# A change to a kernel

A Trainium2 kernel in Tile for eight cores. Each change is traced through the code before it is run; then its result is given, and at the end why.

## The inputs

From the reference program:

~~~python
kernel_name = 'mk_cond_seq_d2_seqx_r4_c72371'
~~~

The reference program's inputs, by name, type and shape, before any split over the cores:

~~~text
x: bfloat16 [8, 256, 256]
cond_2048: bfloat16 [8, 512]
mask_BxSx1_fk1: bfloat16 [8, 256, 1]
L0_cond_ln_g: bfloat16 [256]
L0_cond_ln_b: bfloat16 [256]
L0_cond_ada_w: bfloat16 [768, 512]
L0_cond_ada_b: bfloat16 [768]
L0_cond_in_proj_w: bfloat16 [1024, 256]
L0_cond_conv_w: bfloat16 [512, 4]
L0_cond_conv_b: bfloat16 [512]
L0_cond_x_proj_w: bfloat16 [96, 512]
L0_cond_dt_proj_w: bfloat16 [512, 64]
L0_cond_dt_proj_b: bfloat16 [512]
L0_cond_A_log: bfloat16 [512, 16]
L0_cond_D_param: bfloat16 [512]
L0_cond_out_proj_w: bfloat16 [256, 512]
L1_cond_ln_w: bfloat16 [256]
L1_cond_ln_b: bfloat16 [256]
L1_cond_Wq: bfloat16 [256, 256]
L1_cond_bq: bfloat16 [256]
L1_cond_Wk: bfloat16 [256, 256]
L1_cond_bk: bfloat16 [256]
L1_cond_Wv: bfloat16 [256, 256]
L1_cond_bv: bfloat16 [256]
L1_cond_W_emb: bfloat16 [512, 512]
L1_cond_b_emb: bfloat16 [512]
L1_cond_ln2_w: bfloat16 [256]
L1_cond_ln2_b: bfloat16 [256]
L1_cond_W_out: bfloat16 [256, 256]
L1_cond_b_out: bfloat16 [256]
~~~

## The kernel

This version passes the check below.

~~~python
import numpy as np
import concourse.bass as bass
import concourse.tile as tile
from concourse import mybir
from concourse.libnrt import (
    TRN2_NUM_CORES_PER_NODE,
    PhysicalAddress,
    get_dma_mask_from_physical,
    logical_to_physical_core_id,
)
F32 = mybir.dt.float32
BF = mybir.dt.bfloat16
AF = mybir.ActivationFunctionType
OP = mybir.AluOpType
AX = mybir.AxisListType
PS = bass.MemoryType.PSUM
ET = mybir.EngineType
NODE = TRN2_NUM_CORES_PER_NODE
ENGINES = 8
ALL = ("core_a", "core_b", "hbm")
def input_shard_spec():
    return {
        "x": (ALL, None, None),
        "cond_2048": (ALL, None),
        "mask_BxSx1_fk1": (ALL, None, None),
    }
def kernel(tc, ins, outs):
    nc = tc.nc
    with (
        tc.tile_pool(name="const", bufs=1) as cp,
        tc.tile_pool(name="wk", bufs=2) as wk,
        tc.tile_pool(name="dram", bufs=1, space=bass.MemoryType.DRAM) as dp,
    ):
        with tc.manual_schedule(engines={ET.PE, ET.Activation, ET.DVE, ET.Pool, ET.SP}):
            mine, every = body(tc, ins, cp, wk, dp)
        gather(tc, outs[0], mine, every)
def routes(node_id_4):
    phys = [logical_to_physical_core_id(lg, node_id_4, trn_type="TRN2") for lg in range(NODE)]
    table = {}
    for lg, ps in enumerate(phys):
        pd = phys[lg - lg % 8]
        legal = get_dma_mask_from_physical(ps, pd)
        engines = [e for e in range(16) if legal >> e & 1][:ENGINES]
        assert len(engines) == ENGINES
        pa = PhysicalAddress.from_phys(pd)
        table[ps] = (lg % 8, pa.pnc, pa.rid, sum(1 << e for e in engines))
    return table
def gather(tc, out, mine, every):
    nc = tc.nc
    orr = out.rearrange("b (c p) d -> c p b d", p=128)
    n = NODE if routes(0) == routes(1) else 2 * NODE
    with tc.collective(replica_groups=[list(range(8))], shared_outs=[e[:] for e in every], sems=2) as cc:
        for arm in tc.SwitchCoreId([ET.Pool, ET.SP], n=n):
            rank, pnc, rid, mask = routes(arm.node_id_4 & 1)[arm.pa.phys]
            for c in range(2):
                cc.remote_dma(every[c][:, rank, :], mine[c][:], remote_sem=cc.sems[c], pid=pnc, routing_id=rid, dma_engine_mask=mask)
            if rank == 0:
                for c in range(2):
                    cc.wait_inc(cc.sems[c], 8 * ENGINES, acquire=[every[c][:]])
                    nc.sync.dma_start(out=orr[c], in_=every[c][:])
def body(tc, ins, cp, wk, dp):
    nc = tc.nc
    pe, act, dve, pool, sp = nc.tensor, nc.scalar, nc.vector, nc.gpsimd, nc.sync
    x = ins["x"]
    cond = ins["cond_2048"]
    mask = ins["mask_BxSx1_fk1"]
    L0 = {k[len("L0_cond_"):]: v for k, v in ins.items() if k.startswith("L0_cond_")}
    L1 = {k[len("L1_cond_"):]: v for k, v in ins.items() if k.startswith("L1_cond_")}
    blk_np = np.kron(np.eye(4, dtype=np.float32), np.ones((32, 32), np.float32))
    hd_np = np.kron(np.eye(4, dtype=np.float32), np.ones((32, 1), np.float32))
    aff_np = np.zeros((128, 4), np.float32)
    aff_np[0] = (0.0, 1.0, 0, 0)
    aff_np[1] = (-1.0, 999424.0, 0, 0)
    aff_np[2] = (-1.0, 576.0, 0, 0)
    const_d = nc.inline_tensor(np.concatenate([blk_np, hd_np, aff_np], axis=1))
    act.preload_act_table_set("silu_and_others")
    warm = cp.tile([128, 512], BF, name="warm")
    dve.memset(warm[:], 0.0)
    ones_f = cp.tile([128, 128], BF, name="ones_f")
    dve.memset(ones_f[:], 1.0)
    ident = cp.tile([128, 128], BF, name="ident")
    pool.affine_select(out=ident[:], in_=ones_f[:], pattern=[[-1, 128]], base=0, channel_multiplier=1, compare_op=OP.is_equal, fill=0.0)
    x_sb = cp.tile([128, 2, 256], BF, name="x_sb")
    xr = x[0].rearrange("(c p) d -> p c d", p=128)
    sp.dma_start(out=x_sb[:], in_=xr)
    cbc = cp.tile([128, 512], BF, name="cbc")
    act.dma_start(out=cbc[:], in_=cond[0].partition_broadcast(128))
    ada_w = cp.tile([128, 6, 512], BF, name="ada_w")
    adr = L0["ada_w"].rearrange("(k p) c -> p k c", p=128)
    sp.dma_start(out=ada_w[:, 2:4, :], in_=adr[:, 2:4, :])
    rowsA = cp.tile([10, 128], BF, name="rowsA")
    rowsC = cp.tile([8, 128], BF, name="rowsC")
    rowsB = cp.tile([18, 128], BF, name="rowsB")
    def prow(t, src, off, k, eng):
        eng.dma_start(out=t[off : off + k, :], in_=src.rearrange("(k p) -> k p", p=128))
    win = cp.tile([128, 8, 256], BF, name="win")
    winr = L0["in_proj_w"].rearrange("(k p) d -> p k d", p=128)
    prow(rowsA, L0["ada_b"], 0, 6, act)
    sp.dma_start(out=ada_w[:, 0:2, :], in_=adr[:, 0:2, :])
    sp.dma_start(out=win[:, 0:4, :], in_=winr[:, 0:4, :])
    prow(rowsA, L0["ln_g"], 6, 2, act)
    prow(rowsA, L0["ln_b"], 8, 2, act)
    prow(rowsC, L0["conv_b"], 0, 4, pool)
    prow(rowsC, cond[0], 4, 4, pool)
    conv_w = cp.tile([128, 4, 4], BF, name="conv_w")
    sp.dma_start(out=conv_w[:], in_=L0["conv_w"].rearrange("(k p) c -> p k c", p=128))
    sp.dma_start(out=win[:, 4:8, :], in_=winr[:, 4:8, :])
    xpw = cp.tile([96, 512], BF, name="xpw")
    sp.dma_start(out=xpw[:], in_=L0["x_proj_w"][:, :])
    dpw = cp.tile([128, 4, 64], BF, name="dpw")
    sp.dma_start(out=dpw[:], in_=L0["dt_proj_w"].rearrange("(k p) r -> p k r", p=128))
    dpT = cp.tile([65, 512], BF, name="dpT")
    sp.dma_start(out=dpT[64:65, :], in_=L0["dt_proj_b"].rearrange("(o n) -> o n", o=1))
    alog = cp.tile([128, 4, 16], BF, name="alog")
    sp.dma_start(out=alog[:], in_=L0["A_log"].rearrange("(k p) n -> p k n", p=128))
    sp.dma_start(out=ada_w[:, 4:6, :], in_=adr[:, 4:6, :])
    dprm_b = cp.tile([128, 4], BF, name="dprm_b")
    sp.dma_start(out=dprm_b[:], in_=L0["D_param"].rearrange("(k p) -> p k", p=128))
    wout = cp.tile([128, 2, 512], BF, name="wout")
    sp.dma_start(out=wout[:], in_=L0["out_proj_w"].rearrange("(k p) d -> p k d", p=128))
    wemb = cp.tile([128, 4, 512], BF, name="wemb")
    every = [cp.tile([128, 8, 256], BF, name=f"every{c}") for c in range(2)]
    neghalf = cp.tile([128, 2], F32, name="neghalf")
    pool.memset(neghalf[:], -0.5)
    a_t = [cp.tile([128, 16, 256], F32, name=f"a{i}") for i in range(2)]
    for t in a_t:
        dve.memset(t[:, :, 0:1], 0.0)
    xin = cp.tile([128, 4, 259], BF, name="xin")
    dve.memset(xin[:, :, 0:3], 0.0)
    va = cp.tile([128, 2, 2, 129], BF, name="va")
    pool.memset(va[:, :, :, 128:129], 1.0)
    ones_p = cp.tile([128, 256], BF, name="ones_p")
    kq3 = cp.tile([128, 256], BF, name="kq3")
    kb3 = cp.tile([128, 256], BF, name="kb3")
    bq = cp.tile([128, 256], BF, name="bq")
    bv = cp.tile([128, 256], BF, name="bv")
    bo = cp.tile([128, 256], BF, name="bo")
    xdbl = cp.tile([65, 256], BF, name="xdbl")
    dve.memset(xdbl[64:65, :], 1.0)
    for t in (ones_p, kq3, kb3, bq, bv, bo):
        dve.memset(t[:], 0.0)
    dve.memset(ones_p[0:1, :], 1.0)
    dve.memset(kq3[0:1, :], 1.0)
    dve.memset(kb3[0:3, :], 1.0)
    eps = cp.tile([128, 1], F32, name="eps")
    pool.memset(eps[:], 1e-5)
    pro = tc.tile_pool(name="pro", bufs=7, space=PS)
    pp = pro.__enter__()
    prw = tc.tile_pool(name="prw", bufs=1, space=PS)
    pw = prw.__enter__()
    wps = pw.tile([128, 512], F32, name="wps")
    def warmup(n, t=None, w=512):
        for _ in range(n):
            pe.matmul((wps if t is None else t)[:, 0:w], lhsT=warm[:, 0:128], rhs=warm[:, 0:w], start=True, stop=True)
    warmup(9)
    sc = cp.tile([128, 512], BF, name="sc")
    act.activation(out=sc[:], in_=cbc[:], func=AF.Silu)
    ada = cp.tile([128, 6], F32, name="ada")
    junk = cp.tile([128, 512], BF, name="junk")
    junk2 = cp.tile([128, 512], BF, name="junk2")
    def ada_mm(k):
        dve.scalar_tensor_tensor(out=junk[:], in0=ada_w[:, k, :], scalar=1.0, in1=sc[:], op0=OP.mult, op1=OP.mult, accum_out=ada[:, k : k + 1])
    def ln_stats(src, mv, c):
        st = wk.tile([128, 6], F32, tag="bnst", name="bnst")
        dve.bn_stats(out=st[:], in_=src)
        dve.bn_aggr(out=mv[:, c, :], in_=st[:])
    mv0 = cp.tile([128, 2, 2], F32, name="mv0")
    rs0 = cp.tile([128, 2], F32, name="rs0")
    for c in range(2):
        ln_stats(x_sb[:, c, :], mv0, c)
    pool.tensor_scalar(out=rs0[:], in0=mv0[:, :, 1], scalar1=1e-5, scalar2=1.0, op0=OP.add, op1=OP.mult)
    pool.tensor_tensor(out=rs0[:], in0=rs0[:], in1=neghalf[:], op=OP.pow)
    junk3 = [cp.tile([128, 512], BF, name=f"junk3{i}") for i in range(3)]
    pool.tensor_tensor(out=junk3[0][:], in0=ada_w[:, 1, :], in1=sc[:], op=OP.mult)
    cdiag = cp.tile([128, 16, 128], BF, name="cdiag")
    cwf = conv_w[:].rearrange("p k c -> p (k c)")
    for g in range(2):
        pool.affine_select(out=cdiag[:, g * 8 : g * 8 + 8, :], in_=cwf[:, g * 8 : g * 8 + 8].rearrange("p (n o) -> p n o", o=1).broadcast_to([128, 8, 128]), pattern=[[0, 8], [-1, 128]], base=0, channel_multiplier=1, compare_op=OP.is_equal, fill=0.0)
    for i, k in enumerate((4, 5)):
        pool.tensor_tensor(out=junk3[1 + i][:], in0=ada_w[:, k, :], in1=sc[:], op=OP.mult)
    ddiag = cp.tile([128, 4, 128], BF, name="ddiag")
    pool.affine_select(out=ddiag[:], in_=dprm_b[:].rearrange("p (n o) -> p n o", o=1).broadcast_to([128, 4, 128]), pattern=[[0, 4], [-1, 128]], base=0, channel_multiplier=1, compare_op=OP.is_equal, fill=0.0)
    cen = cp.tile([128, 2, 256], BF, name="cen")
    pool.memset(cen[:], -1.0 / 256)
    pool.affine_select(out=cen[:], in_=cen[:], pattern=[[128, 2], [-1, 256]], base=0, channel_multiplier=1, compare_op=OP.not_equal, fill=255.0 / 256)
    avg = cp.tile([128, 128], BF, name="avg")
    pool.memset(avg[:], 1.0 / 256)
    l1bz = cp.tile([128, 2, 128], BF, name="l1bz")
    pool.memset(l1bz[:], 0.0)
    blk = cp.tile([128, 128], BF, name="blk")
    xT = cp.tile([128, 2, 256], BF, name="xT")
    woTc = cp.tile([128, 4, 256], BF, name="woTc")
    pk_ps = pp.tile([128, 10], BF, tag="p", name="pk_ps")
    cols = cp.tile([128, 10], F32, name="cols")
    ada_b, ln_g, ln_b = cols[:, 0:6], cols[:, 6:8], cols[:, 8:10]
    colsC = cp.tile([128, 8], F32, name="colsC")
    conv_b, ccol = colsC[:, 0:4], colsC[:, 4:8]
    xn = cp.tile([128, 2, 256], BF, name="xn")
    xnT = [cp.tile([128, 256], BF, name=f"xnT{dk}") for dk in range(2)]
    winT = cp.tile([128, 2, 1024], BF, name="winT")
    xpT = cp.tile([128, 4, 96], BF, name="xpT")
    s1 = cp.tile([128, 2], F32, name="s1")
    b1 = cp.tile([128, 2], F32, name="b1")
    sg = cp.tile([128, 2], F32, name="sg")
    tb = cp.tile([128, 2], F32, name="tb")
    m2 = cp.tile([128, 2], F32, name="m2")
    ada_mm(2)
    ada_mm(3)
    for c in range(2):
        dve.tensor_scalar(out=xn[:, c, :], in0=x_sb[:, c, :], scalar1=mv0[:, c, 0:1], scalar2=rs0[:, c : c + 1], op0=OP.subtract, op1=OP.mult)
    ada_mm(0)
    pe.transpose(pk_ps[:], rowsA[:], ident[0:10, 0:10])
    tpx = []
    for dk in range(2):
        t = pp.tile([128, 512], BF, tag="p", name="tpx")
        for e in range(4):
            pe.transpose(t[:, e * 128 : (e + 1) * 128], win[:, e, dk * 128 : (dk + 1) * 128], ident[:])
        tpx.append(t)
    warmup(3)
    xnT_ps = []
    for dk in range(2):
        t = pp.tile([128, 256], BF, tag="p", name="xnT_ps")
        for c in range(2):
            pe.transpose(t[:, c * 128 : (c + 1) * 128], xn[:, c, dk * 128 : (dk + 1) * 128], ident[:])
        xnT_ps.append(t)
    pc_ps = pp.tile([128, 8], BF, tag="p", name="pc_ps")
    pe.transpose(pc_ps[:], rowsC[:], ident[0:8, 0:8])
    tpz = []
    for dk in range(2):
        t = pp.tile([128, 512], BF, tag="p", name="tpz")
        for e in range(4):
            pe.transpose(t[:, e * 128 : (e + 1) * 128], win[:, 4 + e, dk * 128 : (dk + 1) * 128], ident[:])
        tpz.append(t)
    warmup(2)
    dve.tensor_copy(cols[:], pk_ps[:])
    dve.tensor_mul(s1[:], ada[:, 2:4], ln_g)
    dve.scalar_tensor_tensor(out=sg[:], in0=ada_b[:, 2:4], scalar=1.0, in1=ln_g, op0=OP.add, op1=OP.mult)
    dve.tensor_mul(m2[:], ada[:, 2:4], ln_b)
    dve.scalar_tensor_tensor(out=tb[:], in0=ada_b[:, 2:4], scalar=1.0, in1=ln_b, op0=OP.add, op1=OP.mult)
    dve.tensor_add(s1[:], s1[:], sg[:])
    dve.tensor_add(m2[:], m2[:], ada_b[:, 0:2])
    dve.tensor_add(tb[:], tb[:], m2[:])
    act.activation(out=winT[:, 0, 0:512], in_=tpx[0][:], func=AF.Copy)
    act.activation(out=junk3[0][:], in_=junk3[0][:], func=AF.Copy, accum_out=ada[:, 1:2])
    act.activation(out=winT[:, 1, 0:512], in_=tpx[1][:], func=AF.Copy)
    dve.tensor_add(b1[:], tb[:], ada[:, 0:2])
    act.activation(out=xnT[0][:], in_=xnT_ps[0][:], func=AF.Identity, scale=s1[:, 0:1], bias=b1[:, 0:1])
    dve.tensor_scalar(out=xnT[1][:], in0=xnT_ps[1][:], scalar1=s1[:, 1:2], scalar2=b1[:, 1:2], op0=OP.mult, op1=OP.add)
    dve.tensor_copy(winT[:, 0, 512:1024], tpz[0][:])
    act.activation(out=winT[:, 1, 512:1024], in_=tpz[1][:], func=AF.Copy)
    p_x = []
    for g in range(2):
        p = pp.tile([128, 2, 256], F32, tag="p", name="p_x")
        for i in range(2):
            e = g * 2 + i
            for dk in range(2):
                pe.matmul(p[:, i, :], lhsT=winT[:, dk, e * 128 : (e + 1) * 128], rhs=xnT[dk][:], start=(dk == 0), stop=(dk == 1))
        p_x.append(p)
    dve.tensor_copy(xin[:, 0:2, 3:259], p_x[0][:])
    dve.tensor_copy(xin[:, 2:4, 3:259], p_x[1][:])
    dve.tensor_copy(colsC[:], pc_ps[:])
    u = cp.tile([128, 4, 256], BF, name="u")
    zs = cp.tile([128, 4, 256], BF, name="zs")
    def conv(k):
        p = pp.tile([128, 256], F32, tag="p", name="p_c")
        for j in range(4):
            pe.matmul(p[:], lhsT=cdiag[:, k * 4 + j, :], rhs=xin[:, k, j : j + 256], start=(j == 0), stop=(j == 3))
        act.activation(out=u[:, k, :], in_=p[:], func=AF.Silu, bias=conv_b[:, k : k + 1])
    def zproj(g):
        p = pp.tile([128, 2, 256], F32, tag="p", name="p_z")
        for i in range(2):
            e = g * 2 + i
            for dk in range(2):
                pe.matmul(p[:, i, :], lhsT=winT[:, dk, 512 + e * 128 : 512 + (e + 1) * 128], rhs=xnT[dk][:], start=(dk == 0), stop=(dk == 1))
        act.activation(out=zs[:, g * 2 : g * 2 + 2, :], in_=p[:], func=AF.Silu)
    tpxp = pp.tile([128, 4, 96], BF, tag="p", name="tp_xp")
    for k in range(4):
        pe.transpose(tpxp[:, k, :], xpw[:, k * 128 : (k + 1) * 128], ident[0:96, 0:96])
    tpdp = pp.tile([64, 512], BF, tag="p", name="tp_dp")
    for k in range(4):
        pe.transpose(tpdp[:, k * 128 : (k + 1) * 128], dpw[:, k, :], ident[:])
    zproj(0)
    zproj(1)
    scol = cp.tile([128, 4], BF, name="scol")
    act.activation(out=scol[:], in_=ccol, func=AF.Silu)
    dve.tensor_copy(xpT[:], tpxp[:])
    dve.tensor_copy(dpT[0:64, :], tpdp[:])
    for k in range(4):
        conv(k)
    p_xd = pp.tile([96, 256], F32, tag="p", name="p_xd")
    for k in range(4):
        pe.matmul(p_xd[:], lhsT=xpT[:, k, :], rhs=u[:, k, :], start=(k == 0), stop=(k == 3))
    p_bt = pp.tile([128, 2, 16], F32, tag="p", name="p_bt")
    for c in range(2):
        for k in range(4):
            pe.matmul(p_bt[:, c, :], lhsT=u[:, k, c * 128 : (c + 1) * 128], rhs=xpT[:, k, 64:80], start=(k == 0), stop=(k == 3))
    act.preload_act_table_set("natural_log_exp_and_others")
    dve.tensor_copy(xdbl[0:64, :], p_xd[0:64, :])
    bt = cp.tile([128, 2, 16], F32, name="bt")
    dve.tensor_copy(bt[:], p_bt[:])
    cT = cp.tile([96, 256], BF, name="cT")
    acol = cp.tile([128, 4, 16], F32, name="acol")
    dt = cp.tile([128, 4, 256], F32, name="dt")
    dtu = cp.tile([128, 4, 256], BF, name="dtu")
    dtuT = cp.tile([128, 2, 512], BF, name="dtuT")
    bd = cp.tile([128, 2, 16, 128], BF, name="bd")
    pdt = {}
    def dt_mm(k):
        p = pp.tile([128, 256], F32, tag="p", name="p_dt0") if k == 0 else pg.tile([128, 256], F32, tag="g", name="p_dt")
        pe.matmul(p[:], lhsT=dpT[:, k * 128 : (k + 1) * 128], rhs=xdbl[:], start=True, stop=True)
        pdt[k] = p
    tsp = {}
    def dt_abs(k, on_dve=False):
        t1 = wk.tile([128, 256], F32, tag="sp1", name="sp1")
        if on_dve:
            dve.tensor_scalar_min(t1[:], pdt[k][:], 40.0)
        else:
            act.activation(out=t1[:], in_=pdt[k][:], func=AF.Abs)
        tsp[k] = t1
    def dt_act(k):
        t1 = tsp[k]
        act.activation(out=t1[:], in_=t1[:], func=AF.Exp, scale=-1.0)
        act.activation(out=t1[:], in_=t1[:], func=AF.Ln, bias=1.0)
    def dt_fin(k):
        dve.scalar_tensor_tensor(out=dt[:, k, :], in0=pdt[k][:], scalar=0.0, in1=tsp[k][:], op0=OP.max, op1=OP.add)
    def dtu_mul(k, eng):
        eng.tensor_tensor(out=dtu[:, k, :], in0=dt[:, k, :], in1=u[:, k, :], op=OP.mult)
    def dtu_T(k, evict):
        tp = pg.tile([128, 2, 128], BF, tag="g", name="tp_dtu")
        for c in range(2):
            pe.transpose(tp[:, c, :], dtu[:, k, c * 128 : (c + 1) * 128], ident[:])
        evict(dtuT[:, :, k * 128 : (k + 1) * 128], tp[:])
    def bd_piece(n0, n):
        for c in range(2):
            pool.affine_select(out=bd[:, c, n0 : n0 + n, :], in_=bt[:, c, n0 : n0 + n].rearrange("p (n o) -> p n o", o=1).broadcast_to([128, n, 128]), pattern=[[0, n], [-1, 128]], base=0, channel_multiplier=1, compare_op=OP.is_equal, fill=0.0)
    def exps(k, ns):
        for n in ns:
            act.activation(out=a_t[k % 2][:, n, 1:256], in_=dt[:, k, 1:256], func=AF.Exp, scale=acol[:, k, n : n + 1])
    dt_mm(0)
    dt_abs(0, True)
    dve.tensor_copy(cT[64:96, :], p_xd[64:96, :])
    cdr = dp.tile([16, 256], BF, name="cdr")
    sp.dma_start(out=cdr[:], in_=cT[80:96, :])
    crep = cp.tile([128, 16, 256], BF, name="crep")
    for g in range(4):
        sp.dma_start(out=crep[:, g * 4 : g * 4 + 4, :], in_=cdr[g * 4 : g * 4 + 4, :].partition_broadcast(128))
    sp.dma_start(out=wemb[:], in_=L1["W_emb"].rearrange("(k p) d -> p k d", p=128))
    const_f = cp.tile([128, 136], F32, name="const_f")
    sp.dma_start(out=const_f[:], in_=const_d[:, :])
    prow(rowsB, L1["ln_w"], 0, 2, sp)
    prow(rowsB, L1["ln_b"], 2, 2, sp)
    prow(rowsB, L1["ln2_w"], 4, 2, sp)
    prow(rowsB, L1["ln2_b"], 6, 2, sp)
    prow(rowsB, mask[0].rearrange("t o -> (t o)"), 8, 2, sp)
    prow(rowsB, L1["b_emb"], 10, 4, sp)
    sp.dma_start(out=kb3[0:1, :], in_=L1["bk"].rearrange("(o n) -> o n", o=1))
    for r in range(1, 3):
        sp.dma_start(out=kq3[r : r + 1, :], in_=mask[0].rearrange("t o -> o t"))
    for t, nm in ((bq, "bq"), (bv, "bv"), (bo, "b_out")):
        sp.dma_start(out=t[0:1, :], in_=L1[nm].rearrange("(o n) -> o n", o=1))
    w1 = {}
    for nm in ("Wk", "Wq", "Wv", "W_out"):
        w1[nm] = cp.tile([128, 2, 256], BF, name=nm)
        sp.dma_start(out=w1[nm][:], in_=L1[nm].rearrange("(k p) d -> p k d", p=128))
    act.activation(out=tsp[0][:], in_=tsp[0][:], func=AF.Exp)
    act.activation(out=acol[:], in_=alog[:], func=AF.Exp)
    act.activation(out=tsp[0][:], in_=tsp[0][:], func=AF.Ln, bias=1.0)
    for n in range(2):
        for c in range(2):
            dve.tensor_scalar_mul(bd[:, c, n, :], ident[:], bt[:, c, n : n + 1])
    dve.tensor_scalar_mul(acol[:], acol[:], -1.0)
    dve.tensor_tensor(out=dt[:, 0, :], in0=pdt[0][:], in1=tsp[0][:], op=OP.max)
    prw.__exit__(None, None, None)
    pro.__exit__(None, None, None)
    pgm = tc.tile_pool(name="pg", bufs=3, space=PS, reuse_waits="tile")
    pg = pgm.__enter__()
    pym = tc.tile_pool(name="py", bufs=1, space=PS, reuse_waits="tile")
    py = pym.__enter__()
    pbm = tc.tile_pool(name="pb", bufs=2, space=PS, reuse_waits="tile")
    pb = pbm.__enter__()
    wq = py.tile([128, 256], F32, tag="y", name="wq")
    warmup(6, wq, 256)
    dt_mm(1)
    dt_abs(1)
    bd_piece(2, 2)
    for g in range(1, 4):
        bd_piece(g * 4, 4)
    exps(0, range(0, 6))
    warmup(4, wq, 256)
    dtu_mul(0, dve)
    dtu_T(0, dve.tensor_copy)
    dt_act(1)
    exps(0, range(6, 16))
    yg = cp.tile([128, 4, 256], BF, name="yg")
    h_t = [cp.tile([128, 16, 256], BF, name=f"h{i}") for i in range(2)]
    hc_t = [cp.tile([128, 16, 256], BF, name=f"hc{i}") for i in range(2)]
    woT = cp.tile([128, 4, 256], BF, name="woT")
    wog = cp.tile([128, 2, 512], BF, name="wog")
    ypd = {}
    S = {}
    def b_mm(k, g):
        bp = pb.tile([128, 4, 256], F32, tag="b", name="bp")
        for r in range(0, 4, 2):
            for c in range(2):
                pe.matmul(bp[:, r : r + 2, c * 128 : (c + 1) * 128], lhsT=dtuT[:, c, k * 128 : (k + 1) * 128], rhs=bd[:, c, g * 4 + r : g * 4 + r + 2, :], start=True, stop=True)
        return bp
    def scan(k, g, bp, lo=0, n=4, blo=None):
        blo = lo if blo is None else blo
        ns = slice(g * 4 + lo, g * 4 + lo + n)
        dve.tensor_tensor_scan(
            out=h_t[k % 2][:, ns, :].rearrange("p n t -> p (n t)"),
            data0=a_t[k % 2][:, ns, :].rearrange("p n t -> p (n t)"),
            data1=bp[:, blo : blo + n, :].rearrange("p n t -> p (n t)"),
            initial=0.0, op0=OP.mult, op1=OP.add,
        )
    def cmul(k, g, eng, lo=0, n=4):
        ns = slice(g * 4 + lo, g * 4 + lo + n)
        eng.tensor_tensor(out=hc_t[k % 2][:, ns, :], in0=h_t[k % 2][:, ns, :], in1=crep[:, ns, :], op=OP.mult)
    def y_start(k):
        yp = py.tile([128, 256], F32, tag="y", name="yp")
        pe.matmul(yp[:], lhsT=ddiag[:, k, :], rhs=u[:, k, :], start=True, stop=False)
        ypd[k] = yp
    def y_warm(k, n=2):
        for _ in range(n):
            pe.matmul(ypd[k][:], lhsT=warm[:, 0:128], rhs=warm[:, 0:256], start=False, stop=False)
    def y_acc(k, ns):
        for n in ns:
            pe.matmul(ypd[k][:], lhsT=ident[:], rhs=hc_t[k % 2][:, n, :], start=False, stop=(n == 15))
    def y_gate(k, c=None):
        ts = slice(0, 256) if c is None else slice(c * 128, c * 128 + 128)
        dve.tensor_tensor(out=yg[:, k, ts], in0=ypd[k][:, ts], in1=zs[:, k, ts], op=OP.mult)
    def out_mm(k, p):
        for c in range(2):
            pe.matmul(p[:, c, :], lhsT=yg[:, k, c * 128 : (c + 1) * 128], rhs=woT[:, k, :], start=(k == 0), stop=(k == 3))
    CS = [slice(0, 128), slice(128, 256)]
    bps = {}
    first = []
    for r in range(2):
        bp = pg.tile([128, 2, 256], F32, tag="g", name="bpf")
        for c in range(2):
            pe.matmul(bp[:, :, c * 128 : (c + 1) * 128], lhsT=dtuT[:, c, 0:128], rhs=bd[:, c, r * 2 : r * 2 + 2, :], start=True, stop=True)
        first.append(bp)
    bps[1] = b_mm(0, 1)
    for k in range(4):
        for g in range(4):
            i = k * 4 + g
            last = k == 3 and g == 3
            if last:
                scan(k, g, bps[i], 0, 2)
                scan(k, g, bps[i], 2, 2)
                cmul(k, g, dve, 0, 2)
                cmul(k, g, dve, 2, 2)
            elif i == 0:
                for lo in (0, 2):
                    scan(k, g, first[lo // 2], lo, 2, 0)
                    cmul(k, g, pool, lo, 2)
            else:
                scan(k, g, bps[i])
                cmul(k, g, pool)
            if g == 0 and k < 2:
                dt_mm(k + 2)
            if i + 2 < 16:
                bps[i + 2] = b_mm((i + 2) // 4, (i + 2) % 4)
            if i == 15:
                p_T = []
                for e in range(2):
                    p_T.append(pg.tile([128, 256], F32, tag="g", name="p_T"))
                    for eb in range(2):
                        pe.matmul(p_T[e][:], lhsT=cen[:, eb, CS[e]], rhs=xT[:, eb, :], start=(eb == 0), stop=False)
                    for kk in range(3):
                        pe.matmul(p_T[e][:], lhsT=woTc[:, kk, CS[e]], rhs=yg[:, kk, :], start=False, stop=False)
            if i >= 1:
                pk_, pg_ = (i - 1) // 4, (i - 1) % 4
                if pg_ == 0:
                    y_start(pk_)
                y_warm(pk_)
                y_acc(pk_, range(pg_ * 4, pg_ * 4 + 4))
            if i == 0:
                dt_fin(1)
                dtu_mul(1, pool)
                dtu_T(1, act.copy)
            if g == 0:
                if k < 3:
                    exps(k + 1, range(0, 6))
                if k < 2:
                    dt_abs(k + 2)
                    dt_act(k + 2)
            if g == 1:
                if k >= 1:
                    y_gate(k - 1)
                if 1 <= k < 3:
                    dtu_T(k + 1, act.copy)
                if k < 3:
                    exps(k + 1, range(6, 16))
                if k == 0:
                    for j_, k_ in enumerate((4, 5)):
                        act.activation(out=junk3[1 + j_][:], in_=junk3[1 + j_][:], func=AF.Copy, accum_out=ada[:, k_ : k_ + 1])
                if k == 1:
                    ada_g = cp.tile([128, 2], F32, name="ada_g")
                    dve.tensor_add(ada_g[:], ada[:, 4:6], ada_b[:, 4:6])
                    for e in range(2):
                        dve.tensor_scalar_mul(wog[:, e, :], wout[:, e, :], ada_g[:, e : e + 1])
                    p = pg.tile([128, 4], F32, tag="g", name="p_emb")
                    for e in range(4):
                        for kk in range(4):
                            pe.matmul(p[:, e : e + 1], lhsT=wemb[:, kk, e * 128 : (e + 1) * 128], rhs=scol[:, kk : kk + 1], start=(kk == 0), stop=(kk == 3))
                    S["emb_p"] = p
                    p = pg.tile([128, 14], BF, tag="g", name="p_colB")
                    pe.transpose(p[:], rowsB[0:14, :], ident[0:14, 0:14])
                    S["colB_p"] = p
                if k == 2:
                    for h in range(2):
                        tp = pg.tile([128, 2, 256], F32, tag="g", name="tp_woc")
                        for kk in range(2):
                            ds = slice((h * 2 + kk) * 128, (h * 2 + kk) * 128 + 128)
                            for e in range(2):
                                pe.matmul(tp[:, kk, :], lhsT=wog[:, e, ds], rhs=cen[:, e, :], start=(e == 0), stop=(e == 1))
                        act.activation(out=woTc[:, h * 2 : h * 2 + 2, :], in_=tp[:], func=AF.Copy)
                if k == 3:
                    for t, nm in ((kb3, "Wk"), (bq, "Wq"), (bv, "Wv")):
                        p = pg.tile([128, 256], F32, tag="g", name="p_bias")
                        pe.matmul(p[:], lhsT=ident[:], rhs=t[:], start=True, stop=False)
                        for dk in range(2):
                            pe.matmul(p[:], lhsT=l1bz[:, dk, :], rhs=w1[nm][:, dk, :], start=False, stop=(dk == 1))
                        act.copy(t[:], p[:])
            if g == 3 and k == 2:
                tp = pg.tile([128, 4, 256], BF, tag="g", name="tp_wo")
                for kk in range(4):
                    for e in range(2):
                        pe.transpose(tp[:, kk, e * 128 : (e + 1) * 128], wog[:, e, kk * 128 : (kk + 1) * 128], ident[:])
                act.activation(out=woT[:], in_=tp[:], func=AF.Copy)
            if g == 2 and k == 0:
                tp = pg.tile([128, 2, 256], BF, tag="g", name="tp_x")
                for eb in range(2):
                    for c in range(2):
                        pe.transpose(tp[:, eb, CS[c]], x_sb[:, c, CS[eb]], ident[:])
                act.copy(xT[:], tp[:])
            if g == 3 and k < 2:
                dt_fin(k + 2)
            if g == 0 and 1 <= k < 3:
                dtu_mul(k + 1, pool)
            if g == 2 and k == 1:
                colB = cp.tile([128, 14], F32, name="colB")
                act.copy(colB[:], S["colB_p"][:])
                act.copy(l1bz[:, :, 0], colB[:, 2:4])
                act.copy(blk[:], const_f[:, 0:128])
            if g == 2 and k == 2:
                emb = cp.tile([128, 4], F32, name="emb")
                s2 = cp.tile([128, 2], F32, name="s2")
                b2 = cp.tile([128, 2], F32, name="b2")
                dve.tensor_add(emb[:], S["emb_p"][:], colB[:, 10:14])
                dve.tensor_scalar(out=kq3[0:3, :], in0=kq3[0:3, :], scalar1=const_f[0:3, 132:133], scalar2=const_f[0:3, 133:134], op0=OP.add, op1=OP.mult)
                dve.scalar_tensor_tensor(out=s2[:], in0=emb[:, 0:2], scalar=1.0, in1=colB[:, 4:6], op0=OP.add, op1=OP.mult)
                dve.scalar_tensor_tensor(out=b2[:], in0=emb[:, 0:2], scalar=1.0, in1=colB[:, 6:8], op0=OP.add, op1=OP.mult)
                dve.tensor_add(b2[:], b2[:], emb[:, 2:4])
    l1w, mcf = colB[:, 0:2], colB[:, 8:10]
    y_acc(3, range(12, 16))
    y_gate(3)
    for e in range(2):
        pe.matmul(p_T[e][:], lhsT=woTc[:, 3, CS[e]], rhs=yg[:, 3, :], start=False, stop=True)
    pbm.__exit__(None, None, None)
    pom = tc.tile_pool(name="po", bufs=2, space=PS, reuse_waits="tile")
    pop = pom.__enter__()
    pem = tc.tile_pool(name="pe", bufs=2, space=PS, reuse_waits="tile")
    pep = pem.__enter__()
    wp2 = py.tile([128, 256], F32, tag="y", name="wp2")
    def et(shape, name, dt_=F32):
        return pep.tile(shape, dt_, tag="e", name=name)
    def gt(shape, name, dt_=F32):
        return pg.tile(shape, dt_, tag="g", name=name)
    sq = cp.tile([128, 2, 256], BF, name="sq")
    rsb = cp.tile([128, 256], F32, name="rsb")
    xn1T = cp.tile([128, 2, 256], BF, name="xn1T")
    for e in range(2):
        act.activation(out=sq[:, e, :], in_=p_T[e][:], func=AF.Square)
    po = []
    def po_start(c):
        p = pop.tile([128, 256], F32, tag="o", name="p_o")
        pe.matmul(p[:], lhsT=ident[:], rhs=x_sb[:, c, :], start=True, stop=False)
        pe.matmul(p[:], lhsT=ones_p[:, 0:128], rhs=bo[:], start=False, stop=False)
        for k in range(4):
            pe.matmul(p[:], lhsT=yg[:, k, CS[c]], rhs=woT[:, k, :], start=False, stop=False)
        po.append(p)
    po_start(0)
    p_var = gt([128, 256], "p_var")
    for e in range(2):
        pe.matmul(p_var[:], lhsT=avg[:], rhs=sq[:, e, :], start=(e == 0), stop=(e == 1))
    act.activation(out=rsb[:], in_=p_var[:], func=AF.Ln, bias=eps[:])
    act.activation(out=rsb[:], in_=rsb[:], func=AF.Exp, scale=-0.5)
    po_start(1)
    for e in range(2):
        dve.scalar_tensor_tensor(out=xn1T[:, e, :], in0=p_T[e][:], scalar=l1w[:, e : e + 1], in1=rsb[:], op0=OP.mult, op1=OP.mult)
    pk = []
    for j in range(2):
        p = et([128, 256], "pk")
        pe.matmul(p[:], lhsT=kb3[:, CS[j]], rhs=kq3[:], start=True, stop=False)
        pk.append(p)
    warmup(4, wp2, 256)
    for j in range(2):
        for dk in range(2):
            pe.matmul(pk[j][:], lhsT=w1["Wk"][:, dk, CS[j]], rhs=xn1T[:, dk, :], start=False, stop=(dk == 1))
    def zero_start(name):
        p = gt([128, 2, 256], name)
        pe.matmul(p[:].rearrange("p c d -> p (c d)"), lhsT=warm[:, 0:128], rhs=warm[:], start=True, stop=False)
        return p
    def td_proj(p, w, b, lhs=None, last=True):
        for c in range(2):
            pe.matmul(p[:, c, :], lhsT=ones_p[:, 0:128] if lhs is None else lhs[:, CS[c]], rhs=b[:], start=False, stop=False)
            for dk in range(2):
                pe.matmul(p[:, c, :], lhsT=xn1T[:, dk, CS[c]], rhs=w[:, dk, :], start=False, stop=(last and c == 1 and dk == 1))
    nkm = cp.tile([128, 2], F32, name="nkm")
    kdg = cp.tile([128, 2, 128], BF, name="kdg")
    nqm = cp.tile([128, 16], BF, name="nqm")
    nqx = cp.tile([128, 2, 8, 32], BF, name="nqx")
    pqq = zero_start("pqq")
    td_proj(pqq, w1["Wq"], bq)
    pkt = zero_start("pkt")
    td_proj(pkt, w1["Wk"], kb3, kq3, last=False)
    pq2 = zero_start("pq2")
    for j in range(2):
        pe.matmul(pq2[:, j, :], lhsT=bq[:, CS[j]], rhs=ones_p[:], start=False, stop=False)
        for dk in range(2):
            pe.matmul(pq2[:, j, :], lhsT=w1["Wq"][:, dk, CS[j]], rhs=xn1T[:, dk, :], start=False, stop=False)
    for j in range(2):
        dve.tensor_reduce(out=nkm[:, j : j + 1], in_=pk[j][:], axis=AX.X, op=OP.max, negate=True)
        pool.tensor_scalar_mul(kdg[:, j, :], ident[:], nkm[:, j : j + 1])
    dve.tensor_reduce(out=nqm[:], in_=pqq[:].rearrange("p c (h e) -> p (c h) e", e=32), axis=AX.X, op=OP.max, negate=True)
    dve.tensor_copy(nqx[:], nqm[:].rearrange("p (c h o) -> p c h o", c=2, o=1).broadcast_to([128, 2, 8, 32]))
    for j in range(2):
        for c in range(2):
            pe.matmul(pkt[:, c, CS[j]], lhsT=ones_f[:], rhs=kdg[:, j, :], start=False, stop=(j == 1 and c == 1))
    ke = cp.tile([128, 2, 256], BF, name="ke")
    act.activation(out=ke[:], in_=pkt[:], func=AF.Exp)
    pv = et([128, 2, 256], "pv")
    pe.matmul(pv[:].rearrange("p c d -> p (c d)"), lhsT=warm[:, 0:128], rhs=warm[:], start=True, stop=False)
    td_proj(pv, w1["Wv"], bv)
    for c in range(2):
        act.activation(out=va[:, c, :, 0:128], in_=pv[:, c, :].rearrange("p (j d) -> p j d", j=2), func=AF.Copy, scale=mcf[:, c : c + 1])
    for j in range(2):
        for c in range(2):
            pe.matmul(pq2[:, j, CS[c]], lhsT=nqx[:, c, j * 4 : j * 4 + 4, :].rearrange("p h e -> p (h e)"), rhs=ident[:], start=False, stop=(j == 1 and c == 1))
    qe = cp.tile([128, 2, 256], BF, name="qe")
    act.activation(out=qe[:], in_=pq2[:], func=AF.Exp)
    act.preload_act_table_set("silu_and_others")
    pa = et([128, 2, 129], "pa")
    for j in range(2):
        for c in range(2):
            pe.matmul(pa[:, j, :], lhsT=ke[:, c, CS[j]], rhs=va[:, c, j, :], start=(c == 0), stop=(c == 1))
    krs = cp.tile([128, 2], F32, name="krs")
    att = cp.tile([128, 2, 128], BF, name="att")
    dve.reciprocal(krs[:], pa[:, :, 128])
    for j in range(2):
        dve.scalar_tensor_tensor(out=att[:, j, :], in0=pa[:, j, 0:128], scalar=krs[:, j : j + 1], in1=const_f[:, 0:128], op0=OP.mult, op1=OP.mult)
    pqs = gt([128, 2, 256], "pqs")
    for j in range(2):
        pe.matmul(pqs[:, j, :], lhsT=blk[:], rhs=qe[:, j, :], start=True, stop=True)
    qrs = cp.tile([128, 2, 256], BF, name="qrs")
    with nc.allow_low_precision("softmax denominators in bf16"):
        dve.reciprocal(qrs[:], pqs[:])
    qn = cp.tile([128, 2, 256], BF, name="qn")
    dve.tensor_tensor(out=qn[:], in0=qe[:], in1=qrs[:], op=OP.mult)
    warmup(6, wp2, 256)
    mv2 = cp.tile([128, 2, 2], F32, name="mv2")
    rs2 = cp.tile([128, 2], F32, name="rs2")
    y2 = cp.tile([128, 2, 256], BF, name="y2")
    hT = cp.tile([128, 2, 256], BF, name="hT")
    mine = [cp.tile([128, 256], BF, name=f"mine{c}") for c in range(2)]
    pys = []
    for c in range(2):
        p = gt([128, 2, 128], "p_y")
        for j in range(2):
            pe.matmul(p[:, j, :], lhsT=qn[:, j, CS[c]], rhs=att[:, j, :], start=True, stop=True)
        pys.append(p[:].rearrange("p j d -> p (j d)"))
    warmup(12, wp2, 256)
    sts = []
    for c in range(2):
        st = wk.tile([128, 6], F32, tag="bnst", name="bnst")
        dve.bn_stats(out=st[:], in_=pys[c])
        sts.append(st)
    for c in range(2):
        dve.bn_aggr(out=mv2[:, c, :], in_=sts[c][:])
    dve.tensor_scalar_add(rs2[:], mv2[:, :, 1], 1e-5)
    pool.tensor_tensor(out=rs2[:], in0=rs2[:], in1=neghalf[:], op=OP.pow)
    for c in range(2):
        dve.tensor_scalar(out=y2[:, c, :], in0=pys[c], scalar1=mv2[:, c, 0:1], scalar2=rs2[:, c : c + 1], op0=OP.subtract, op1=OP.mult)
        tpo = et([128, 2, 128], "tp_y2", BF)
        for dk in range(2):
            pe.transpose(tpo[:, dk, :], y2[:, c, CS[dk]], ident[:])
        for dk in range(2):
            act.activation(out=hT[:, dk, CS[c]], in_=tpo[:, dk, :], func=AF.Silu, scale=s2[:, dk : dk + 1], bias=b2[:, dk : dk + 1])
    for c in range(2):
        for j in range(2):
            pe.matmul(po[c][:], lhsT=hT[:, j, CS[c]], rhs=w1["W_out"][:, j, :], start=False, stop=(j == 1))
        dve.tensor_copy(mine[c][:], po[c][:])
    for m in (pem, pom, pym, pgm):
        m.__exit__(None, None, None)
    return mine, every
~~~

## The check

Each version is built for the chip and then run in the instruction-level simulator with its race detector on. The run must end, and the outputs must be finite and agree with the reference within bounds. A version can fail by a data race, a semaphore race, a deadlock, NaN or inf, wrong values, a read of memory that it has not written, or a refusal by the build. The simulator fills memory that was never written with NaN and refuses most reads of bytes that still belong to an earlier tile. Tile gives a tile its slot at its first write; tiles of one tag take their slots in the order in which the code first writes them, while other ready work may be reordered; a deadlock over slots is found when the kernel is built.

## Change 1, to the kernel above

~~~diff
--- before.py
+++ after.py
@@ -185,9 +185,9 @@
     pool.affine_select(out=cen[:], in_=cen[:], pattern=[[128, 2], [-1, 256]], base=0, channel_multiplier=1, compare_op=OP.not_equal, fill=255.0 / 256)
     avg = cp.tile([128, 128], BF, name="avg")
     pool.memset(avg[:], 1.0 / 256)
+    att = cp.tile([128, 2, 132], BF, name="att")
     l1bz = cp.tile([128, 2, 128], BF, name="l1bz")
     pool.memset(l1bz[:], 0.0)
-    blk = cp.tile([128, 128], BF, name="blk")
     xT = cp.tile([128, 2, 256], BF, name="xT")
     woTc = cp.tile([128, 4, 256], BF, name="woTc")
     pk_ps = pp.tile([128, 10], BF, tag="p", name="pk_ps")
@@ -454,6 +454,10 @@
                 for lo in (0, 2):
                     scan(k, g, first[lo // 2], lo, 2, 0)
                     cmul(k, g, pool, lo, 2)
+            elif i == 14:
+                scan(k, g, bps[i])
+                cmul(k, g, pool, 0, 2)
+                cmul(k, g, pool, 2, 2)
             else:
                 scan(k, g, bps[i])
                 cmul(k, g, pool)
@@ -473,7 +477,8 @@
                 pk_, pg_ = (i - 1) // 4, (i - 1) % 4
                 if pg_ == 0:
                     y_start(pk_)
-                y_warm(pk_)
+                if i < 15:
+                    y_warm(pk_)
                 y_acc(pk_, range(pg_ * 4, pg_ * 4 + 4))
             if i == 0:
                 dt_fin(1)
@@ -543,7 +548,8 @@
                 colB = cp.tile([128, 14], F32, name="colB")
                 act.copy(colB[:], S["colB_p"][:])
                 act.copy(l1bz[:, :, 0], colB[:, 2:4])
-                act.copy(blk[:], const_f[:, 0:128])
+                for j in range(2):
+                    act.copy(att[:, j, 128:132], const_f[:, 128:132])
             if g == 2 and k == 2:
                 emb = cp.tile([128, 4], F32, name="emb")
                 s2 = cp.tile([128, 2], F32, name="s2")
@@ -563,7 +569,7 @@
     pop = pom.__enter__()
     pem = tc.tile_pool(name="pe", bufs=2, space=PS, reuse_waits="tile")
     pep = pem.__enter__()
-    wp2 = py.tile([128, 256], F32, tag="y", name="wp2")
+    pqq = py.tile([128, 2, 256], F32, tag="y", name="pqq")
     def et(shape, name, dt_=F32):
         return pep.tile(shape, dt_, tag="e", name=name)
     def gt(shape, name, dt_=F32):
@@ -581,61 +587,60 @@
         for k in range(4):
             pe.matmul(p[:], lhsT=yg[:, k, CS[c]], rhs=woT[:, k, :], start=False, stop=False)
         po.append(p)
-    po_start(0)
-    p_var = gt([128, 256], "p_var")
+    def bias_start(p, lhs, b):
+        for c in range(2):
+            pe.matmul(p[:, c, :], lhsT=lhs[:, CS[c]], rhs=b[:], start=(c == 0), stop=False)
+    def proj_td(p, nm, last=True):
+        for c in range(2):
+            for dk in range(2):
+                pe.matmul(p[:, c, :], lhsT=xn1T[:, dk, CS[c]], rhs=w1[nm][:, dk, :], start=False, stop=(last and c == 1 and dk == 1))
+    pk = [None, None]
+    def pk_start(j):
+        pk[j] = et([128, 256], "pk")
+        pe.matmul(pk[j][:], lhsT=kb3[:, CS[j]], rhs=kq3[:], start=True, stop=False)
+    pkt = gt([128, 2, 256], "pkt")
+    bias_start(pkt, kq3, kb3)
+    p_var = et([128, 256], "p_var")
+    pk_start(0)
+    bias_start(pqq, ones_p, bq)
     for e in range(2):
         pe.matmul(p_var[:], lhsT=avg[:], rhs=sq[:, e, :], start=(e == 0), stop=(e == 1))
     act.activation(out=rsb[:], in_=p_var[:], func=AF.Ln, bias=eps[:])
     act.activation(out=rsb[:], in_=rsb[:], func=AF.Exp, scale=-0.5)
+    po_start(0)
+    pk_start(1)
     po_start(1)
     for e in range(2):
         dve.scalar_tensor_tensor(out=xn1T[:, e, :], in0=p_T[e][:], scalar=l1w[:, e : e + 1], in1=rsb[:], op0=OP.mult, op1=OP.mult)
-    pk = []
-    for j in range(2):
-        p = et([128, 256], "pk")
-        pe.matmul(p[:], lhsT=kb3[:, CS[j]], rhs=kq3[:], start=True, stop=False)
-        pk.append(p)
-    warmup(4, wp2, 256)
     for j in range(2):
         for dk in range(2):
             pe.matmul(pk[j][:], lhsT=w1["Wk"][:, dk, CS[j]], rhs=xn1T[:, dk, :], start=False, stop=(dk == 1))
-    def zero_start(name):
-        p = gt([128, 2, 256], name)
-        pe.matmul(p[:].rearrange("p c d -> p (c d)"), lhsT=warm[:, 0:128], rhs=warm[:], start=True, stop=False)
-        return p
-    def td_proj(p, w, b, lhs=None, last=True):
-        for c in range(2):
-            pe.matmul(p[:, c, :], lhsT=ones_p[:, 0:128] if lhs is None else lhs[:, CS[c]], rhs=b[:], start=False, stop=False)
-            for dk in range(2):
-                pe.matmul(p[:, c, :], lhsT=xn1T[:, dk, CS[c]], rhs=w[:, dk, :], start=False, stop=(last and c == 1 and dk == 1))
     nkm = cp.tile([128, 2], F32, name="nkm")
     kdg = cp.tile([128, 2, 128], BF, name="kdg")
     nqm = cp.tile([128, 16], BF, name="nqm")
     nqx = cp.tile([128, 2, 8, 32], BF, name="nqx")
-    pqq = zero_start("pqq")
-    td_proj(pqq, w1["Wq"], bq)
-    pkt = zero_start("pkt")
-    td_proj(pkt, w1["Wk"], kb3, kq3, last=False)
-    pq2 = zero_start("pq2")
+    proj_td(pqq, "Wq")
+    pq2 = gt([128, 2, 256], "pq2")
+    pv = gt([128, 2, 256], "pv")
+    bias_start(pv, ones_p, bv)
+    proj_td(pv, "Wv")
+    proj_td(pkt, "Wk", last=False)
+    bias_start(pq2, bq, ones_p)
     for j in range(2):
-        pe.matmul(pq2[:, j, :], lhsT=bq[:, CS[j]], rhs=ones_p[:], start=False, stop=False)
         for dk in range(2):
             pe.matmul(pq2[:, j, :], lhsT=w1["Wq"][:, dk, CS[j]], rhs=xn1T[:, dk, :], start=False, stop=False)
     for j in range(2):
         dve.tensor_reduce(out=nkm[:, j : j + 1], in_=pk[j][:], axis=AX.X, op=OP.max, negate=True)
-        pool.tensor_scalar_mul(kdg[:, j, :], ident[:], nkm[:, j : j + 1])
+        act.activation(out=kdg[:, j, :], in_=ident[:], func=AF.Copy, scale=nkm[:, j : j + 1])
     dve.tensor_reduce(out=nqm[:], in_=pqq[:].rearrange("p c (h e) -> p (c h) e", e=32), axis=AX.X, op=OP.max, negate=True)
     dve.tensor_copy(nqx[:], nqm[:].rearrange("p (c h o) -> p c h o", c=2, o=1).broadcast_to([128, 2, 8, 32]))
+    for c in range(2):
+        act.activation(out=va[:, c, :, 0:128], in_=pv[:, c, :].rearrange("p (j d) -> p j d", j=2), func=AF.Copy, scale=mcf[:, c : c + 1])
     for j in range(2):
         for c in range(2):
             pe.matmul(pkt[:, c, CS[j]], lhsT=ones_f[:], rhs=kdg[:, j, :], start=False, stop=(j == 1 and c == 1))
     ke = cp.tile([128, 2, 256], BF, name="ke")
     act.activation(out=ke[:], in_=pkt[:], func=AF.Exp)
-    pv = et([128, 2, 256], "pv")
-    pe.matmul(pv[:].rearrange("p c d -> p (c d)"), lhsT=warm[:, 0:128], rhs=warm[:], start=True, stop=False)
-    td_proj(pv, w1["Wv"], bv)
-    for c in range(2):
-        act.activation(out=va[:, c, :, 0:128], in_=pv[:, c, :].rearrange("p (j d) -> p j d", j=2), func=AF.Copy, scale=mcf[:, c : c + 1])
     for j in range(2):
         for c in range(2):
             pe.matmul(pq2[:, j, CS[c]], lhsT=nqx[:, c, j * 4 : j * 4 + 4, :].rearrange("p h e -> p (h e)"), rhs=ident[:], start=False, stop=(j == 1 and c == 1))
@@ -646,20 +651,14 @@
     for j in range(2):
         for c in range(2):
             pe.matmul(pa[:, j, :], lhsT=ke[:, c, CS[j]], rhs=va[:, c, j, :], start=(c == 0), stop=(c == 1))
+    wp2 = py.tile([128, 256], F32, tag="y", name="wp2")
+    warmup(6, wp2, 256)
     krs = cp.tile([128, 2], F32, name="krs")
-    att = cp.tile([128, 2, 128], BF, name="att")
     dve.reciprocal(krs[:], pa[:, :, 128])
     for j in range(2):
-        dve.scalar_tensor_tensor(out=att[:, j, :], in0=pa[:, j, 0:128], scalar=krs[:, j : j + 1], in1=const_f[:, 0:128], op0=OP.mult, op1=OP.mult)
-    pqs = gt([128, 2, 256], "pqs")
-    for j in range(2):
-        pe.matmul(pqs[:, j, :], lhsT=blk[:], rhs=qe[:, j, :], start=True, stop=True)
-    qrs = cp.tile([128, 2, 256], BF, name="qrs")
-    with nc.allow_low_precision("softmax denominators in bf16"):
-        dve.reciprocal(qrs[:], pqs[:])
-    qn = cp.tile([128, 2, 256], BF, name="qn")
-    dve.tensor_tensor(out=qn[:], in0=qe[:], in1=qrs[:], op=OP.mult)
-    warmup(6, wp2, 256)
+        dve.scalar_tensor_tensor(out=att[:, j, 0:128], in0=pa[:, j, 0:128], scalar=krs[:, j : j + 1], in1=const_f[:, 0:128], op0=OP.mult, op1=OP.mult)
+    yn = cp.tile([128, 2, 256], F32, name="yn")
+    qrs = cp.tile([128, 2, 8], F32, name="qrs")
     mv2 = cp.tile([128, 2, 2], F32, name="mv2")
     rs2 = cp.tile([128, 2], F32, name="rs2")
     y2 = cp.tile([128, 2, 256], BF, name="y2")
@@ -667,22 +666,23 @@
     mine = [cp.tile([128, 256], BF, name=f"mine{c}") for c in range(2)]
     pys = []
     for c in range(2):
-        p = gt([128, 2, 128], "p_y")
+        p = gt([128, 2, 132], "p_y")
         for j in range(2):
-            pe.matmul(p[:, j, :], lhsT=qn[:, j, CS[c]], rhs=att[:, j, :], start=True, stop=True)
-        pys.append(p[:].rearrange("p j d -> p (j d)"))
-    warmup(12, wp2, 256)
-    sts = []
-    for c in range(2):
-        st = wk.tile([128, 6], F32, tag="bnst", name="bnst")
-        dve.bn_stats(out=st[:], in_=pys[c])
-        sts.append(st)
+            pe.matmul(p[:, j, :], lhsT=qe[:, j, CS[c]], rhs=att[:, j, :], start=True, stop=True)
+        pys.append(p)
+    warmup(16, wp2, 256)
+    for c in range(2):
+        dve.reciprocal(qrs[:, c, :].rearrange("p (j h) -> p j h", j=2), pys[c][:, :, 128:132])
+    sts = [wk.tile([128, 6], F32, tag="bnst", name="bnst") for c in range(2)]
+    for c in range(2):
+        dve.tensor_tensor(out=yn[:, c, :].rearrange("p (j h e) -> p j h e", j=2, e=32), in0=pys[c][:, :, 0:128].rearrange("p j (h e) -> p j h e", e=32), in1=qrs[:, c, :].rearrange("p (j h o) -> p j h o", j=2, o=1).broadcast_to([128, 2, 4, 32]), op=OP.mult)
+    for c in range(2):
+        dve.bn_stats(out=sts[c][:], in_=yn[:, c, :])
     for c in range(2):
         dve.bn_aggr(out=mv2[:, c, :], in_=sts[c][:])
-    dve.tensor_scalar_add(rs2[:], mv2[:, :, 1], 1e-5)
-    pool.tensor_tensor(out=rs2[:], in0=rs2[:], in1=neghalf[:], op=OP.pow)
-    for c in range(2):
-        dve.tensor_scalar(out=y2[:, c, :], in0=pys[c], scalar1=mv2[:, c, 0:1], scalar2=rs2[:, c : c + 1], op0=OP.subtract, op1=OP.mult)
+    pool.tensor_scalar(out=rs2[:], in0=mv2[:, :, 1], scalar1=1e-5, scalar2=-0.5, op0=OP.add, op1=OP.pow)
+    for c in range(2):
+        dve.tensor_scalar(out=y2[:, c, :], in0=yn[:, c, :], scalar1=mv2[:, c, 0:1], scalar2=rs2[:, c : c + 1], op0=OP.subtract, op1=OP.mult)
         tpo = et([128, 2, 128], "tp_y2", BF)
         for dk in range(2):
             pe.transpose(tpo[:, dk, :], y2[:, c, CS[dk]], ident[:])
~~~

### Trace

1. Hunks in order.
 - `att` moves early as `[128, 2, 132]` BF; `blk` is dropped.
 - At i=14 `cmul` splits into (0,2) and (2,2).
 - `y_warm` is skipped at i=15.
 - The copy into `blk` becomes two copies of `const_f[:, 128:132]` into `att[:, j, 128:132]`.
 - Tag "y": `pqq` replaces `wp2`.
 - The front is reordered: `bias_start`/`proj_td` replace `zero_start`/`td_proj`, and `p_var` moves from tag "g" to "e".
 - `kdg` moves from Pool to ACT; `pv` moves from "e" to "g".
 - `pqs`, `qn` and the bf16 `qrs` go; `p_y` is `[128, 2, 132]`; `yn` and an F32 `qrs` appear.
 - `rs2` becomes one Pool `tensor_scalar` with add and pow.

2. i=14 is k=3, g=2. The split writes n=8..9 and 10..11 of `hc_t[1]`; `y_acc(3, range(8, 12))` at i=15 reads exactly those four. The dropped `y_warm` added `warm`, which is zero, with `start=False`; `y_start(3)` at i=13 still opens the group and `stop=(n == 15)` closes it. Values are unchanged.

3. Who writes `att` cols 128:132 before the `p_y` matmuls? ACT does at k=1, g=2. Host columns are blk 0:128, `hd_np` 128:132, `aff_np` 132:136, so `hd_np` is copied, and `const_f` is loaded earlier on SP. Columns 0:128 come from the two `scalar_tensor_tensor`. All 132 columns of both j are written. The only readers of `blk` were the `pqs` matmuls, also removed.

4. PSUM space: pg 3 + py 1 + po 2 + pe 2 = 8 banks. `pqq` is 2×256×4 = 2048 B, one bank, in a slot that held 1 KiB tiles; slots are padded to a bank, so py stays at one. `p_y` is 2×132×4 = 1056 B, within one bank.

5. Tag "e", two slots. By first write: `pk[0]` (`pk_start(0)`), then `p_var`, then `pk[1]`. Could `pk[1]` wait on `pk[0]`'s slot? `pk[0]` is freed only by its `tensor_reduce`, after projections that PE issues later than `pk_start(1)`; strict rotation in first-write order would then be a cycle. In the passing code "g" holds `p_dt(1)`, `tp_dtu`, `bpf` 0, `bpf` 1. Rotation would give `bpf` 1 the slot of `p_dt(1)`, which is freed by `dt_fin(1)`, placed on DVE after the scan of `bpf` 1. That would lock, yet it builds, so a slot comes from whatever is free. `pk[1]` takes `p_var`'s slot after `act.activation(out=rsb[:], in_=p_var[:], func=AF.Ln...`. That Ln needs only the `p_var` matmuls, already ahead on PE. No cycle. Then `pa` and two `tp_y2` follow tiles freed by DVE reduces and DVE reads of `pa`.

6. Tag "g", three slots. `p_T[0]`, `p_T[1]` hold two; the three `p_bias` were freed by `act.copy(t[:], p[:])` at i=13, so `pkt` takes the third. `pv` is written before `pq2`; both need the `p_T` slots, freed by the two `xn1T` instructions on DVE. Those need `rsb`, from `p_var`, ahead on PE; `proj_td(pqq, "Wq")` waits for `xn1T` anyway. `p_y` 0 and 1 then need two of `pkt`, `pv`, `pq2`, all read by ACT (`ke`, `va`, `qe`) before `pa` and `p_y` can proceed. No later PE work is required.

7. Tag "y". `bias_start(pqq, ...)` waits for `y_gate(3)`, which needs only `y_acc(3, range(12, 16))`, earlier on PE. `wp2` is first written after the `pa` matmuls and waits for the `nqm` reduce of `pqq`, which depends on earlier PE work. Closed.

8. `bias_start` has `start=(c == 0)`: is the c=1 half accumulated onto garbage? The Trainium skill's PSUM page says a `first_mm` matmul clears the written bits of the whole 2 KiB bank in the quadrants it writes. The tile fills one bank and M=128 covers all quadrants, so c=1 finds clear bits and overwrites. No other `start=True` goes into `pkt`, `pqq`, `pv` or `pq2`. The operands match the old ones: `kq3` with `kb3` for `pkt`, `bq[:, CS[j]]` with `ones_p` for `pq2`; `ones_p[:, CS[1]]` equals `ones_p[:, 0:128]`, since row 0 is ones over 256 columns. `kb3`, `bq`, `bv` were finished at i=13, `kq3` at i=10.

9. `kdg` on ACT: Copy with a `[128, 1]` scale, the form `va` already uses. ACT order is Ln, Exp, kdg 0, kdg 1, va 0, va 1, ke, qe. kdg needs `nkm` from DVE, whose `pk` reduces need only PE projections. `va` needs `pv`, which PE issues before the kdg matmuls. `ke` needs kdg. No loop.

10. Algebra: column 128+h of `p_y` sums `qe` over the 32 rows of head h for a token, the former `blk` sum. `att` is masked block-diagonal, so output d in head h uses only that head's rows; division after the matmul gives the same value. Each head has an entry near exp(0), so the sum is not zero. j=1's `start=True` clears bits, not j=0's data, and each half is a single matmul.

11. DVE operands: `reciprocal` maps `[128, 2, 4]` PSUM to `qrs[:, c, :]` viewed as j=2, h=4. `tensor_tensor` has `[128, 2, 4, 32]` everywhere: strides 132, 32, 1 in PSUM, and 4, 1, 0 in `qrs`. That is three free dims, one PSUM input, F32 output; no low-precision allowance is needed. `yn` is fully written before `bn_stats`, and both `bnst` tiles fit bufs=2.

12. `rs2`: Pool reads `mv2` in SBUF with immediates 1e-5 and -0.5, add then pow. Is pow legal in this form? The kernel runs pow on Pool through `tensor_tensor`, and add/mult through Pool `tensor_scalar`; the Trainium skill does not say whether the combination is allowed. The value equals the old pair. This stays a residual doubt about the build.

13. SBUF: `yn` adds 2048 B and `qrs` 64 B, while `qn` and the old `qrs` free 2048 B and `blk` 256 B; `att` grows 16 B. Net shrinkage.

14. Weighing: no step reaches a failure. The riskiest new access is `pk_start(1)` reusing `p_var`'s bank while `pk[0]` is open; the Ln read preceding it closes that. The half-bank overwrite is closed by `start=(c == 0)`. Pool pow with immediates is the remaining doubt. The forecast is a pass.

Verdict before the run: it passes the check (chance of passing: 80 in 100).

### Result

The version was refused by the build.

~~~text
AssertionError: tensor_scalar on nc.gpsimd: op0=add and op1=pow must each be one of bypass, add, subtract, mult, max, min, is_equal, is_gt, is_ge, is_le, is_lt, the Pool engine's TENSOR_SCALAR op set (neuron-cc: NCC_IXCG966 "Instruction engine check failed (Pool)"; a bit-vector op pair is a Vector-engine-only form there, NCC_IBIR766). not_equal and the bit-vector ops run on nc.vector.tensor_scalar; divide, pow, mod and abs_max on neither engine's tensor_scalar
~~~

## Trying a fix

Step 12 of the trace named this doubt. The message's `op0=add and op1=pow` are the two ops of the new `pool.tensor_scalar` on `rs2`, with immediates 1e-5 and -0.5. `pow` is outside the listed Pool set, and `nc.vector.tensor_scalar` is no way out. The repair keeps the add on Pool and takes the power from the `tensor_tensor` with `neghalf`.

~~~diff
--- before.py
+++ after.py
@@ -681,5 +681,6 @@
     for c in range(2):
         dve.bn_aggr(out=mv2[:, c, :], in_=sts[c][:])
-    pool.tensor_scalar(out=rs2[:], in0=mv2[:, :, 1], scalar1=1e-5, scalar2=-0.5, op0=OP.add, op1=OP.pow)
+    pool.tensor_scalar(out=rs2[:], in0=mv2[:, :, 1], scalar1=1e-5, scalar2=1.0, op0=OP.add, op1=OP.mult)
+    pool.tensor_tensor(out=rs2[:], in0=rs2[:], in1=neghalf[:], op=OP.pow)
     for c in range(2):
         dve.tensor_scalar(out=y2[:, c, :], in0=yn[:, c, :], scalar1=mv2[:, c, 0:1], scalar2=rs2[:, c : c + 1], op0=OP.subtract, op1=OP.mult)
~~~

Both Pool instructions repeat the pair that already makes `rs0`, with the same shapes, so the build should take them. Each lane reads back its own partition, `neghalf` is still -0.5, and no tile or slot is added. The refusal stopped the build early, so a later fault may still show: slot order in tags "e" and "g", the 132-column `p_y`, or the four-dimensional views of `yn`. None looks broken, so a pass is likely. Chance of passing: 82 in 100.

The patched version passed the check.

The run confirms that the split pair builds and that the outputs stay within bounds in the simulator; the patched version was not run on a chip. It cures the fault, since no `tensor_scalar` is asked for `pow`. The add stays on Pool, where the change had put it; only the fusion into one instruction is given up. The change's other hunks passed together with it, none tested alone.

## Why change 1 failed

The deciding rule comes from the message alone: each op of a Pool `tensor_scalar` must be in that instruction's own set, whatever the shapes, slots or order. Before the change the add was a `dve.tensor_scalar_add` and the power a Pool `tensor_tensor` with a tensor exponent, a form in which pow builds here. The build made no program of the failing version.

The trace in hindsight. Step 12 went wrong in its weighing. It noted that the kernel runs pow on Pool through `tensor_tensor` and add/mult through Pool `tensor_scalar`, and left the new pair as "a residual doubt"; step 14 then forecast a pass. Two legal halves were allowed to stand for the untried pair.

The printed code held a strong hint. For `rs0` the passing kernel writes `scalar1=1e-5, scalar2=1.0, op0=OP.add, op1=OP.mult`, a multiplication by one that changes nothing, then a separate `tensor_tensor` pow against a whole tile, `neghalf`, kept for that exponent. With a fused pow available, neither would be needed. That suggests the rule without proving it; someone who knew the op set could decide the case from the line itself.

In step 5, the inference that a slot comes "from whatever is free" was drawn from the build of the passing kernel. The patched version keeps the slot order of tag "e" that it cleared, and it builds without a deadlock.

To carry over. Whenever a change writes or alters a Pool `tensor_scalar`, by fusing two instructions or otherwise, check each of `op0` and `op1` against that instruction's own op set: pow building in `tensor_tensor` on Pool does not make it legal there. The message rules pow out of the Vector engine's `tensor_scalar` as well.
